# Graph-layer kernel: order of diagonal-tile uses, placement of the transposed prologue activations, ordering around the shared m1 bank, and the leaky-ReLU tail

A Trainium2 kernel in raw Bass, reviewed for correctness before it was run.

## The reference

~~~python
import numpy as np
import jax
import jax.numpy as jnp
def _softmax(x, axis=-1):
    return jax.nn.softmax(x, axis=axis)
def _gelu(x):
    return jax.nn.gelu(x, approximate=True)
def _silu(x):
    return jax.nn.silu(x)
def _sigmoid(x):
    return jax.nn.sigmoid(x)
def _layernorm(x, axis=-1, eps=1e-05):
    m = jnp.mean(x, axis=axis, keepdims=True)
    v = jnp.var(x, axis=axis, keepdims=True)
    return (x - m) / jnp.sqrt(v + eps)
def _scatter_add(tgt, idx, src, axis=0):
    return tgt.at[idx].add(src)
def _segment_sum(src, seg, n):
    return jax.ops.segment_sum(src, seg, n)
kernel_name = 'mk_adj_preln_d1_adj_r2_1d6a3f'
def setup_inputs(seed: int=0):
    np.random.seed(seed)
    _w = jnp.asarray
    def _rec_inputs():
        import jax
        import jax.numpy as jnp
        _gk = jax.random.key(seed)
        x = 0.0002141 + 1 * jax.random.normal(jax.random.fold_in(_gk, 1), (8192, 64), jnp.float32)
        _a = jax.random.bernoulli(jax.random.fold_in(_gk, 2), 0.000976562, (8192, 8192))
        _a = jnp.logical_or(_a, jnp.eye(8192, dtype=bool))
        _af = _a.astype(jnp.float32)
        _af = _af * jax.random.uniform(jax.random.fold_in(_gk, 3), (8192, 8192), jnp.float32, 0.05, 1)
        adj = _af
        return (x, adj)
    x, adj = _rec_inputs()
    def _L0_gnn_setup():
        import jax, jax.numpy as jnp
        import numpy as np
        N = 6144
        D_IN = 64
        D_OUT = 64
        BN_EPS = 1e-05
        LEAKY_SLOPE = 0.01
        def _normalize_adj(A):
            n = A.shape[0]
            idx = jnp.arange(n)
            A = A.at[idx, idx].add(1.0)
            d = jax.lax.rsqrt(A.sum(axis=1))
            return d[:, None] * A * d[None, :]
        key = jax.random.key(seed)
        k_h, k_w, k_b, k_a = jax.random.split(key, 4)
        H = jax.random.normal(k_h, (N, D_IN), dtype=jnp.float32)
        W = jax.random.normal(k_w, (D_IN, D_OUT), dtype=jnp.float32) * (1.0 / np.sqrt(D_IN))
        b = jax.random.normal(k_b, (D_OUT,), dtype=jnp.float32) * 0.01
        gamma = jnp.ones((D_OUT,), dtype=jnp.float32)
        beta = jnp.zeros((D_OUT,), dtype=jnp.float32)
        A = jax.random.uniform(k_a, (N, N), dtype=jnp.float32)
        return {'H': H, 'W': W, 'b': b, 'gamma': gamma, 'beta': beta, 'A': A}
    _L0_gnn_all = _L0_gnn_setup()
    _L0_gnn_in = {k: v for k, v in _L0_gnn_all.items() if k in ('W', 'b', 'gamma', 'beta')}
    del _L0_gnn_all
    return {'x': x, 'adj': adj, 'L0_gnn_W': _L0_gnn_in['W'], 'L0_gnn_b': _L0_gnn_in['b'], 'L0_gnn_gamma': _L0_gnn_in['gamma'], 'L0_gnn_beta': _L0_gnn_in['beta']}
def reference(x, adj, L0_gnn_W, L0_gnn_b, L0_gnn_gamma, L0_gnn_beta):
    import jax
    import jax.numpy as jnp
    def _L0_gnn_ref(H, W, b, gamma, beta, A):
        import jax, jax.numpy as jnp
        import numpy as np
        N = 6144
        D_IN = 64
        D_OUT = 64
        BN_EPS = 1e-05
        LEAKY_SLOPE = 0.01
        def _normalize_adj(A):
            n = A.shape[0]
            idx = jnp.arange(n)
            A = A.at[idx, idx].add(1.0)
            d = jax.lax.rsqrt(A.sum(axis=1))
            return d[:, None] * A * d[None, :]
        A_hat = _normalize_adj(A)
        X = H @ W + b
        out = A_hat @ X
        mean = out.mean(axis=0)
        var = out.var(axis=0)
        out = (out - mean) * jax.lax.rsqrt(var + BN_EPS) * gamma + beta
        return jax.nn.leaky_relu(out, negative_slope=LEAKY_SLOPE)
    h = jnp.maximum(_layernorm(x, axis=-1), 0.0)
    x = x + _L0_gnn_ref(h, L0_gnn_W, L0_gnn_b, L0_gnn_gamma, L0_gnn_beta, adj)
    return x
_drawn_inputs = setup_inputs
def setup_inputs(seed=0):
    import zlib
    import numpy as np
    out = dict(_drawn_inputs(seed))
    spreads = {'L0_gnn_gamma': (1.0, 0.2), 'L0_gnn_beta': (0.0, 0.1)}
    factors = {'L0_gnn_b': 22.399}
    for name, (base, spread) in spreads.items():
        noise = np.random.default_rng([zlib.crc32(name.encode()), seed]).standard_normal(out[name].shape)
        drawn = base * np.exp(spread * noise) if base else spread * noise
        out[name] = jnp.asarray(drawn.astype(out[name].dtype))
    for name, factor in factors.items():
        out[name] = (out[name] * factor).astype(out[name].dtype)
    return out
~~~

## The kernel before

This version failed with a data race:

~~~text
PsumBankConflict: PSUM bank conflict (core 0): DVE READ(m1) and the earlier Activation READ(m1) both use PSUM bank 7, partitions 0-31, and nothing orders them: the earlier instruction is Activation instruction #1053 and engine DVE is only synchronized with Activation instructions through #1052. Two engines may not access one 2048-byte PSUM bank within the same 32-partition quadrant at the same time, reads included and whether or not their bytes overlap (here partitions 0-127 on Activation and 0-127 on DVE): the bank is one single-ported RAM per partition and the hardware does not arbitrate. On trn2 the NEFF runs to completion and NRT reports TRAINIUM_NC_ERROR_TYPE_PSUM_COLLISION (NRT_EXEC_COMPLETED_WITH_ERR, code 1004), a colliding read can return corrupted data and a colliding Activation or DVE write is mostly dropped; measured for every pairing of a PE write, an Activation read or write and a DVE read or write in one block, clean across quadrants and across banks. Order the two with a semaphore wait, or put them on different banks. (neuron-cc's scheduler fences such pairs, in a pass concourse does not run; Tile serializes the accesses to each PSUM bank.)
Prior Instruction I-14753 : ACT Activation wait:S[z_tp]>=1 out=[dt.float32@z_set+3840:[[4096, 128], [1, 256]]] in=[dt.float32@m1_set:[[512, 128], [1, 256]], 0, 1, 0] func=ActivationFunctionType.Copy  update:S[z_copied]++1
[cut]
~~~

~~~python
from contextlib import ExitStack
import concourse.bass as bass
from concourse import mybir
P = 128
N = 8192
F = 64
TS = 512
G = N // TS
RB = TS // P
RING = 4
LAG = 3
KEEP_FROM = (10, 13)
CH = 8
CB = N // P // CH
LN_EPS = 1e-5
BN_EPS = 1e-5
SLOPE = 0.01
def make_schedule():
    kept = {}
    for g in range(G):
        for c in range(g + 1, G):
            if (g, c) >= KEEP_FROM:
                kept[(g, c)] = len(kept)
    steps, uses = [], []
    def use(g, c, chain, src, load):
        uses.append(dict(g=g, c=c, chain=chain, src=src, load=load, m=len(uses)))
        return uses[-1]
    loads = []
    ring_at = [0]
    arrived = {}
    def load(g, c):
        if c == g:
            target = ("diag", 0)
        elif (g, c) in kept:
            target = ("keep", kept[(g, c)])
        else:
            target = ("ring", ring_at[0] % RING)
            ring_at[0] += 1
        arrived[target] = arrived.get(target, 0) + 1
        loads.append(dict(g=g, c=c, target=target, nth=arrived[target]))
        return loads[-1]
    diag_load = {}
    keep_load = {}
    sums = {"v": 0, "a": 0}
    for g in range(G):
        pairs = min(g, G - 1 - g)
        order = []
        for i in range(pairs):
            order += [(i, "a"), (g + 1 + i, "v")]
        rest = range(2 * g + 1, G) if g < G / 2 else range(pairs, g)
        order += [(c, "va"[n % 2]) for n, c in enumerate(rest)]
        lowers = 0
        for c, by in order:
            ld = load(g, c)
            sums[by] += 1
            step = dict(kind="tile", g=g, c=c, load=ld, by=by, nth=sums[by], use=None)
            ld["sum"] = (by, sums[by])
            if (g, c) in kept:
                keep_load[(g, c)] = ld
            steps.append(step)
            if c < g:
                step["use"] = use(g, c, g, ld["target"], ld)
                ld["use"] = step["use"]
                lowers += 1
                if lowers == min(2, g):
                    dl = diag_load[g - 1]
                    at = len(steps)
                    u = use(g - 1, g - 1, g - 1, ("diag", 0), dl)
                    dl["use"] = u
                    steps.insert(at, dict(kind="use", g=g - 1, c=g - 1, load=dl, use=u))
        ld = load(g, g)
        diag_load[g] = ld
        sums["v"] += 1
        ld["sum"] = ("v", sums["v"])
        steps.append(dict(kind="diag", g=g, c=g, load=ld, by="v", nth=sums["v"], use=None))
    chain = G
    for g in (0, 14, 1, 13, 2, 12, 3, 11, 4, 10, 5, 6, 7, 8, 9):
        for n, c in enumerate(range(g + 1, G)):
            ld = keep_load[(g, c)] if (g, c) in kept else load(g, c)
            u = use(g, c, chain, ld["target"], ld)
            ld["use"] = u
            steps.append(dict(kind="use", g=g, c=c, load=ld, use=u))
            if g == 0 and n == 1:
                dl = diag_load[G - 1]
                u = use(G - 1, G - 1, G - 1, ("diag", 0), dl)
                dl["use"] = u
                steps.append(dict(kind="use", g=G - 1, c=G - 1, load=dl, use=u))
        chain += 1
    chains = {}
    for u in uses:
        chains.setdefault(u["chain"], []).append(u)
    closes = sorted(chains.values(), key=lambda us: us[-1]["m"])
    for k, us in enumerate(closes):
        for u in us:
            u["first"] = u is us[0]
            u["last"] = u is us[-1]
            u["acc"] = u["chain"] % 2
            u["ends"] = k
    return steps, uses, loads, [us[-1] for us in closes], len(kept)
def layer_kernel(nc, x, adj, w, b, gamma, beta, consts, out):
    fp32, fp32r, bf16 = mybir.dt.float32, mybir.dt.float32r, mybir.dt.bfloat16
    ACT, ALU, AX = mybir.ActivationFunctionType, mybir.AluOpType, mybir.AxisListType
    steps, uses, loads, closing, n_keep = make_schedule()
    close_at = {}
    for k, u in enumerate(closing):
        for stage in range(1, 4):
            close_at.setdefault(u["m"] + stage, []).append((stage, k))
    n_uses = len(uses)
    adj_t = adj.rearrange("(g r p) (c k) -> g c p r k", p=P, r=RB, k=TS)
    x_t = x.rearrange("(n p) f -> p n f", p=P)
    out_t = out.rearrange("(n p) f -> p n f", p=P)
    NB = N // P
    with ExitStack() as ctx:
        def sb(name, shape, dt=fp32):
            return ctx.enter_context(nc.sbuf_tensor(name, shape, dt))
        def sem(name):
            return ctx.enter_context(nc.semaphore(name))
        ring = sb("ring", [P, RING, RB, TS])
        diag = sb("diag", [P, RB, TS])
        keep = sb("keep", [P, n_keep, RB, TS])
        y = sb("y", [P, NB, F])
        z = sb("z", [P, NB * F])
        hi = sb("hi", [P, RB, TS], fp32r)
        lo = sb("lo", [P, RB, TS], fp32r)
        ysplit = sb("ysplit", [P, 2, RB, 2 * F], fp32r)
        closed = sb("closed", [P, TS])
        cst = sb("cst", [P, 2 * P + F])
        ident, half, fold = cst[:, 0:P], cst[:, P:2 * P], cst[:, 2 * P:2 * P + F]
        w2 = sb("w2", [P, 2 * F])
        bias = sb("bias", [P, F])
        gam, bet = sb("gam", [P, 1]), sb("bet", [P, 1])
        junk = sb("junk", [P, RB, TS], bf16)
        rowsum = sb("rowsum", [P, 2, RB, G])
        deg = sb("deg", [P, G, RB])
        dinv = sb("dinv", [P, G, RB])
        power = sb("power", [P, CB])
        mean, var, rstd = sb("mean", [P, CB]), sb("var", [P, CB]), sb("rstd", [P, CB])
        xc = keep[:, n_keep - 1, 0].rearrange("p (b f) -> p b f", f=F)
        sq = keep[:, n_keep - 1, 1].rearrange("p (b f) -> p b f", f=F)
        stats = sb("stats", [P, G, 6])
        mv = sb("mv", [P, 2])
        fin = sb("fin", [P, 8])
        tail_x = keep[:, 0:2].rearrange("p a r k -> p (a r k)")
        tail_o = keep[:, 2:4].rearrange("p a r k -> p (a r k)")
        h_t = closed
        tp = [ctx.enter_context(nc.psum_tensor(f"tp{j}", [P, TS], fp32)) for j in range(RB)]
        acc = [ctx.enter_context(nc.psum_tensor(f"acc{j}", [P, TS], fp32)) for j in range(2)]
        m0 = ctx.enter_context(nc.psum_tensor("m0", [P, TS], fp32))
        m1 = ctx.enter_context(nc.psum_tensor("m1", [P, TS], fp32))
        def tile(target):
            kind, n = target
            return diag[:] if kind == "diag" else (ring if kind == "ring" else keep)[:, n]
        ring_in = [sem(f"ring_in{s}") for s in range(RING)]
        keep_in = [sem(f"keep_in{s}") for s in range(n_keep)]
        diag_in = sem("diag_in")
        x_in, small_in, const_in, w_in = sem("x_in"), sem("small_in"), sem("const_in"), sem("w_in")
        w_zero = sem("w_zero")
        sums_v, sums_a = sem("sums_v"), sem("sums_a")
        diag_ready = sem("diag_ready")
        tp_ready, hi_ready, lo_ready = sem("tp_ready"), sem("hi_ready"), sem("lo_ready")
        used = sem("used")
        y_hi, y_lo = sem("y_hi"), sem("y_lo")
        chain_done = sem("chain_done")
        evacuated, folded, combined = sem("evacuated"), sem("folded"), sem("combined")
        scaled, z_tp, z_stat, z_copied = sem("scaled"), sem("z_tp"), sem("z_stat"), sem("z_copied")
        deg_ready, dinv_ready, y_ready = sem("deg_ready"), sem("dinv_ready"), sem("y_ready")
        v_step, p_step = sem("v_step"), sem("p_step")
        power_set = sem("power_set")
        xc_ready, sq_ready, var_ready, rstd_ready = sem("xc_ready"), sem("sq_ready"), sem("var_ready"), sem("rstd_ready")
        h_ready, ht_tp, ht_ready, x_mm, x_ready = sem("h_ready"), sem("ht_tp"), sem("ht_ready"), sem("x_mm"), sem("x_ready")
        xl_in = sem("xl_in")
        mv_ready, mean_mm, q_ready, var_mm, bnv_ready, bnr_ready, ab_ready = (
            sem(n) for n in ("mv_ready", "mean_mm", "q_ready", "var_mm", "bnv_ready", "bnr_ready", "ab_ready"))
        act_done, out_tp, out_ready, out_st = sem("act_done"), sem("out_tp"), sem("out_ready"), sem("out_st")
        def wait_load(eng, ld):
            kind, n = ld["target"]
            eng.wait_ge(diag_in if kind == "diag" else (ring_in if kind == "ring" else keep_in)[n], 16 * ld["nth"])
        def prologue(n, stage):
            return n // 4 if n < 4 * CH and n % 4 == stage else None
        block = ctx.enter_context(nc.Block())
        @block.sync
        def _(sp):
            sp.dma_start(z[:], x_t).then_inc(x_in, 16)
            last = {}
            for ld in loads:
                before = last.get(ld["target"])
                if before is not None:
                    if "sum" in before and before["target"][0] != "diag":
                        sp.wait_ge(sums_v if before["sum"][0] == "v" else sums_a, before["sum"][1])
                    if "use" in before:
                        sp.wait_ge(tp_ready, RB * (before["use"]["m"] + 1))
                kind, n = ld["target"]
                s = diag_in if kind == "diag" else (ring_in if kind == "ring" else keep_in)[n]
                sp.dma_start(tile(ld["target"]), adj_t[ld["g"], ld["c"]]).then_inc(s, 16)
                last[ld["target"]] = ld
            sp.wait_ge(tp_ready, RB * (1 + max(u["m"] for u in uses if u["src"][0] == "keep")))
            sp.dma_start(tail_x, x_t).then_inc(xl_in, 16)
            for t in range(CH):
                sp.wait_ge(out_ready, t + 1)
                sp.dma_start(out_t[:, CB * t:CB * (t + 1), :],
                             tail_o[:, CB * F * t:CB * F * (t + 1)]).then_inc(out_st, 16)
            sp.wait_ge(out_st, 16 * CH)
        @block.gpsimd
        def _(pool):
            nc.gpsimd.memset(power[:], -0.5).then_inc(power_set, 1)
            pool.wait_ge(power_set, 1)
            seen_groups = [0]
            def scale_group(g):
                pool.wait_ge(deg_ready, g + 1)
                nc.gpsimd.tensor_tensor(dinv[:, g], deg[:, g], power[:, 0:RB], ALU.pow).then_inc(dinv_ready, 1)
                pool.wait_ge(dinv_ready, g + 1)
                pool.wait_ge(x_ready, g // 2 + 1)
                rows = y[:, RB * g:RB * (g + 1), :]
                nc.gpsimd.tensor_tensor(rows, rows, dinv[:, g].unsqueeze(2).to_broadcast([P, RB, F]),
                                        ALU.mult).then_inc(y_ready, 1)
                pool.wait_ge(y_ready, g + 1)
            for n, step in enumerate(steps):
                t = prologue(n, 1)
                if t is not None:
                    pool.wait_ge(var_ready, t + 1)
                    nc.gpsimd.tensor_tensor(rstd[:], var[:], power[:], ALU.pow).then_inc(rstd_ready, 1)
                u = step["use"]
                if u is None:
                    continue
                m, c = u["m"], u["c"]
                if step["kind"] == "use" and c == u["g"]:
                    scale_group(c)
                if m >= 2:
                    pool.wait_ge(used, RB * (m - 1))
                rows = y[:, RB * c:RB * (c + 1), :]
                s = ysplit[:, m % 2]
                nc.gpsimd.tensor_copy(s[:, :, 0:F], rows).then_inc(y_hi, 1)
                pool.wait_ge(y_hi, m + 1)
                nc.gpsimd.tensor_tensor(s[:, :, F:2 * F], rows, s[:, :, 0:F].bitcast(fp32),
                                        ALU.subtract).then_inc(y_lo, 1)
            pool.wait_ge(bnv_ready, 1)
            nc.gpsimd.tensor_tensor(fin[:, 3:4], fin[:, 2:3], power[:, 0:1], ALU.pow).then_inc(bnr_ready, 1)
        @block.tensor
        def _(pe):
            def transposes(u, j):
                m = u["m"]
                if j == 0:
                    if u["src"][0] == "diag":
                        pe.wait_ge(diag_ready, u["g"] + 1)
                    else:
                        wait_load(pe, u["load"])
                if m >= 1:
                    pe.wait_ge(lo_ready, RB * (m - 1) + j + 1)
                for r in range(RB):
                    last = nc.tensor.transpose(tp[j][:, P * r:P * (r + 1)],
                                               tile(u["src"])[:, r, P * j:P * (j + 1)], ident)
                last.then_inc(tp_ready, 1)
            def products(u, j):
                m = u["m"]
                if j == 0:
                    pe.wait_ge(y_lo, m + 1)
                    if u["first"] and u["chain"] >= 2:
                        pe.wait_ge(evacuated, [v["chain"] for v in closing].index(u["chain"] - 2) + 1)
                pe.wait_ge(hi_ready, RB * m + j + 1)
                nc.tensor.matmul(acc[u["acc"]][:], ysplit[:, m % 2, j, :], hi[:, j, :],
                                 start=u["first"] and j == 0, stop=False)
                pe.wait_ge(lo_ready, RB * m + j + 1)
                nc.tensor.matmul(acc[u["acc"]][:], ysplit[:, m % 2, j, :], lo[:, j, :],
                                 start=False, stop=u["last"] and j == RB - 1).then_inc(used, 1)
            def close(stage, k):
                if stage == 2:
                    pe.wait_ge(evacuated, k + 1)
                    if k >= 1:
                        pe.wait_ge(combined, k)
                    else:
                        pe.wait_ge(ht_ready, CH)
                    for r in range(RB):
                        last = nc.tensor.matmul(m0[:, F * r:F * (r + 1)], closed[:, P * r:P * (r + 1)], fold,
                                                start=True, stop=True)
                    last.then_inc(folded, 1)
                if stage == 3 and k >= G - 1:
                    f = k - (G - 1)
                    pe.wait_ge(scaled, f + 1)
                    if f >= 1:
                        pe.wait_ge(z_copied, f)
                        pe.wait_ge(z_stat, f)
                    g = closing[k]["g"]
                    for r in range(2):
                        last = nc.tensor.transpose(m1[:, P * r:P * (r + 1)],
                                                   z[:, 2 * P * g + P * r:2 * P * g + P * (r + 1)], ident)
                    last.then_inc(z_tp, 1)
            pe.wait_ge(const_in, 16)
            u_done = 0
            for n, step in enumerate(steps):
                t = prologue(n, 2)
                if t is not None:
                    pe.wait_ge(h_ready, t + 1)
                    for r in range(RB):
                        last = nc.tensor.transpose(m0[:, P * r:P * (r + 1)],
                                                   xc[:, 2 * r:2 * r + 2, :].rearrange("p b f -> p (b f)"), ident)
                    last.then_inc(ht_tp, 1)
                t = prologue(n, 3)
                if t is not None:
                    if t == 0:
                        pe.wait_ge(w_in, 32)
                    pe.wait_ge(ht_ready, t + 1)
                    if t >= 1:
                        pe.wait_ge(x_ready, t)
                    for r in range(RB):
                        last = nc.tensor.matmul(m1[:, P * r:P * (r + 1)], h_t[:, P * r:P * (r + 1)], w2[:],
                                                start=True, stop=True)
                    last.then_inc(x_mm, 1)
                u = step["use"]
                if u is None:
                    continue
                for j in range(RB):
                    transposes(u, j)
                    v = RB * u["m"] + j - LAG
                    if v >= 0:
                        products(uses[v // RB], v % RB)
                for stage, k in close_at.get(u["m"], ()):
                    close(stage, k)
            for v in range(RB * n_uses - LAG, RB * n_uses):
                products(uses[v // RB], v % RB)
            for m in range(n_uses, n_uses + 3):
                for stage, k in close_at.get(m, ()):
                    close(stage, k)
            pe.wait_ge(mv_ready, 1)
            pe.wait_ge(z_copied, G)
            nc.tensor.matmul(m1[:, 0:1], half, mv[:, 0:1], start=True, stop=True).then_inc(mean_mm, 1)
            pe.wait_ge(q_ready, 1)
            nc.tensor.matmul(m0[:, 0:1], half, fin[:, 1:2], start=True, stop=True).then_inc(var_mm, 1)
            for t in range(CH):
                pe.wait_ge(act_done, t + 1)
                if t >= RB:
                    pe.wait_ge(out_ready, t - RB + 1)
                for r in range(RB):
                    at = CB * F * t + P * r
                    last = nc.tensor.transpose(tp[t % RB][:, P * r:P * (r + 1)], z[:, at:at + P], ident)
                last.then_inc(out_tp, 1)
        @block.scalar
        def _(act):
            act.dma_start(cst[:], consts).then_inc(const_in, 16)
            act.wait_ge(w_zero, 1)
            act.dma_start(w2[0:F, 0:F], w).then_inc(w_in, 16)
            act.dma_start(w2[F:P, F:P], w).then_inc(w_in, 16)
            act.dma_start(bias[:], b.unsqueeze(0).to_broadcast([P, F])).then_inc(small_in, 16)
            for s, v in ((gam, gamma), (bet, beta)):
                for half_at in (0, F):
                    act.dma_start(s[half_at:half_at + F, :], v.unsqueeze(1)).then_inc(small_in, 16)
            def close(stage, k):
                if stage == 1:
                    act.wait_ge(chain_done_value(k)[0], chain_done_value(k)[1])
                    if k >= 1:
                        act.wait_ge(folded, k)
                    else:
                        act.wait_ge(x_mm, CH)
                    nc.scalar.activation(closed[:], acc[closing[k]["acc"]][:], ACT.Copy).then_inc(evacuated, 1)
                if stage == 3 and k >= G - 1:
                    f = k - (G - 1)
                    g = closing[k]["g"]
                    act.wait_ge(z_tp, f + 1)
                    nc.scalar.activation(z[:, 2 * P * g:2 * P * (g + 1)], m1[:, 0:2 * P],
                                         ACT.Copy).then_inc(z_copied, 1)
            def chain_done_value(k):
                return used, RB * (closing[k]["m"] + 1)
            for n, step in enumerate(steps):
                u = step["use"]
                if u is not None:
                    m = u["m"]
                    for j in range(RB):
                        act.wait_ge(tp_ready, RB * m + j + 1)
                        if m >= 1:
                            act.wait_ge(used, RB * (m - 1) + j + 1)
                        nc.scalar.activation(hi[:, j, :], tp[j][:], ACT.Copy).then_inc(hi_ready, 1)
                if step["kind"] == "tile" and step["by"] == "a":
                    wait_load(act, step["load"])
                    g, c = step["g"], step["c"]
                    if g >= 2:
                        act.wait_ge(deg_ready, g - 1)
                    if step["nth"] > 1:
                        act.wait_ge(sums_a, step["nth"] - 1)
                    for r in range(RB):
                        last = nc.scalar.activation(junk[:, r, :], tile(step["load"]["target"])[:, r, :], ACT.Copy,
                                                    accum_out=rowsum[:, g % 2, r, c:c + 1])
                    last.then_inc(sums_a, 1)
                t = prologue(n, 0)
                if t is not None:
                    act.wait_ge(xc_ready, t + 1)
                    nc.scalar.activation(sq, xc, ACT.Square).then_inc(sq_ready, 1)
                t = prologue(n, 2)
                if t is not None:
                    act.wait_ge(ht_tp, t + 1)
                    if t >= 1:
                        act.wait_ge(x_mm, t)
                    nc.scalar.activation(h_t[:], m0[:], ACT.Copy).then_inc(ht_ready, 1)
                if u is not None:
                    for stage, k in close_at.get(u["m"], ()):
                        close(stage, k)
            for m in range(n_uses, n_uses + 3):
                for stage, k in close_at.get(m, ()):
                    close(stage, k)
            act.wait_ge(ab_ready, 1)
            for t in range(CH):
                part = z[:, CB * F * t:CB * F * (t + 1)]
                nc.scalar.activation(part, part, ACT.Lrelu, bias=fin[:, 6:7], scale=fin[:, 5:6],
                                     alpha=SLOPE).then_inc(act_done, 1)
        @block.vector
        def _(dve):
            nc.vector.memset(w2[:], 0.0).then_inc(w_zero, 1)
            own = [0]
            def link(ins):
                own[0] += 1
                ins.then_inc(v_step, 1)
                dve.wait_ge(v_step, own[0])
            def close(stage, k):
                g = closing[k]["g"]
                zg = z[:, 2 * P * g:2 * P * (g + 1)]
                if stage == 2:
                    dve.wait_ge(folded, k + 1)
                    if k < G - 1:
                        nc.vector.tensor_copy(zg, m0[:, 0:2 * P]).then_inc(combined, 1)
                    else:
                        f = k - (G - 1)
                        rows = zg.rearrange("p (r f) -> p r f", f=F)
                        new = m0[:, 0:2 * P].rearrange("p (r f) -> p r f", f=F)
                        by = dinv[:, g].unsqueeze(2).to_broadcast([P, RB, F])
                        if k > G - 1:
                            nc.vector.tensor_tensor(rows, new, rows, ALU.add).then_inc(combined, 1)
                            dve.wait_ge(combined, k + 1)
                            nc.vector.tensor_tensor(rows, rows, by, ALU.mult).then_inc(scaled, 1)
                        else:
                            dve.wait_ge(dinv_ready, G)
                            link(nc.vector.tensor_tensor(rows, new, by, ALU.mult))
                            dve.sem_inc(combined, 1)
                            dve.sem_inc(scaled, 1)
                if stage == 3 and k >= G - 1:
                    f = k - (G - 1)
                    dve.wait_ge(z_tp, f + 1)
                    nc.vector.bn_stats(stats[:, f, :], m1[:, 0:2 * P]).then_inc(z_stat, 1)
            for n, step in enumerate(steps):
                u = step["use"]
                if u is not None:
                    m = u["m"]
                    for j in range(RB):
                        dve.wait_ge(hi_ready, RB * m + j + 1)
                        if m >= 1:
                            dve.wait_ge(used, RB * (m - 1) + j + 1)
                        nc.vector.tensor_tensor(lo[:, j, :], tp[j][:], hi[:, j, :].bitcast(fp32),
                                                ALU.subtract).then_inc(lo_ready, 1)
                g, c = step["g"], step["c"]
                if step["kind"] == "tile" and step["by"] == "v":
                    wait_load(dve, step["load"])
                    nc.vector.tensor_reduce(rowsum[:, g % 2, :, c:c + 1], tile(step["load"]["target"]),
                                            AX.X, ALU.add).then_inc(sums_v, 1)
                if step["kind"] == "diag":
                    wait_load(dve, step["load"])
                    for r in range(RB):
                        at = diag[:, r, P * r:P * (r + 1)]
                        last = nc.vector.tensor_tensor(at, at, ident, ALU.add)
                    last.then_inc(diag_ready, 1)
                    dve.wait_ge(diag_ready, g + 1)
                    nc.vector.tensor_reduce(rowsum[:, g % 2, :, c:c + 1], diag[:], AX.X, ALU.add).then_inc(sums_v, 1)
                    dve.wait_ge(sums_v, step["nth"])
                    dve.wait_ge(sums_a, max(s["nth"] for s in steps[:n] if s["kind"] == "tile" and s["by"] == "a"))
                    nc.vector.tensor_reduce(deg[:, g].unsqueeze(2), rowsum[:, g % 2], AX.X, ALU.add).then_inc(deg_ready, 1)
                t = prologue(n, 0)
                if t is not None:
                    xs = z[:, CB * F * t:CB * F * (t + 1)].rearrange("p (b f) -> p b f", f=F)
                    if t == 0:
                        dve.wait_ge(x_in, 16)
                        dve.wait_ge(const_in, 16)
                        dve.wait_ge(small_in, 80)
                    else:
                        dve.wait_ge(ht_tp, t)
                    link(nc.vector.tensor_reduce(mean[:].unsqueeze(2), xs, AX.X, ALU.add))
                    link(nc.vector.tensor_scalar(mean[:], mean[:], 1.0 / F, None, ALU.mult))
                    nc.vector.tensor_tensor(xc, xs, mean[:].unsqueeze(2).to_broadcast([P, CB, F]),
                                            ALU.subtract).then_inc(xc_ready, 1)
                t = prologue(n, 1)
                if t is not None:
                    dve.wait_ge(sq_ready, t + 1)
                    link(nc.vector.tensor_reduce(var[:].unsqueeze(2), sq, AX.X, ALU.add))
                    nc.vector.tensor_scalar(var[:], var[:], 1.0 / F, LN_EPS, ALU.mult, ALU.add).then_inc(var_ready, 1)
                t = prologue(n, 2)
                if t is not None:
                    dve.wait_ge(rstd_ready, t + 1)
                    link(nc.vector.tensor_scalar(xc, xc, 0.0, None, ALU.max))
                    nc.vector.tensor_tensor(xc, xc, rstd[:].unsqueeze(2).to_broadcast([P, CB, F]),
                                            ALU.mult).then_inc(h_ready, 1)
                t = prologue(n, 3)
                if t is not None:
                    dve.wait_ge(x_mm, t + 1)
                    nc.vector.tensor_tensor(y[:, CB * t:CB * (t + 1), :],
                                            m1[:].rearrange("p (b f) -> p b f", f=F),
                                            bias[:].unsqueeze(1).to_broadcast([P, CB, F]), ALU.add).then_inc(x_ready, 1)
                if u is not None:
                    for stage, k in close_at.get(u["m"], ()):
                        close(stage, k)
            for m in range(n_uses, n_uses + 3):
                for stage, k in close_at.get(m, ()):
                    close(stage, k)
            dve.wait_ge(z_stat, G)
            nc.vector.bn_aggr(mv[:], stats[:].rearrange("p g s -> p (g s)")).then_inc(mv_ready, 1)
            dve.wait_ge(mean_mm, 1)
            dve.wait_ge(mv_ready, 1)
            link(nc.vector.tensor_copy(fin[:, 4:5], m1[:, 0:1]))
            link(nc.vector.tensor_tensor(fin[:, 0:1], mv[:, 0:1], fin[:, 4:5], ALU.subtract))
            link(nc.vector.tensor_tensor(fin[:, 1:2], fin[:, 0:1], fin[:, 0:1], ALU.mult))
            nc.vector.tensor_tensor(fin[:, 1:2], fin[:, 1:2], mv[:, 1:2], ALU.add).then_inc(q_ready, 1)
            dve.wait_ge(var_mm, 1)
            nc.vector.tensor_scalar(fin[:, 2:3], m0[:, 0:1], BN_EPS, None, ALU.add).then_inc(bnv_ready, 1)
            dve.wait_ge(bnr_ready, 1)
            link(nc.vector.tensor_tensor(fin[:, 5:6], fin[:, 3:4], gam[:], ALU.mult))
            link(nc.vector.tensor_tensor(fin[:, 7:8], fin[:, 4:5], fin[:, 5:6], ALU.mult))
            nc.vector.tensor_tensor(fin[:, 6:7], bet[:], fin[:, 7:8], ALU.subtract).then_inc(ab_ready, 1)
            dve.wait_ge(xl_in, 16)
            for t in range(CH):
                dve.wait_ge(out_tp, t + 1)
                span = slice(CB * F * t, CB * F * (t + 1))
                nc.vector.tensor_tensor(tail_o[:, span], tp[t % RB][:], tail_x[:, span],
                                        ALU.add).then_inc(out_ready, 1)
def kernel(x, adj, L0_gnn_W, L0_gnn_b, L0_gnn_gamma, L0_gnn_beta):
    import numpy as np
    import concourse.bacc as bacc
    from concourse.bass_utils import run_bass_kernel_spmd
    eye = np.eye(P, dtype=np.float32)
    same = np.tile(np.eye(F, dtype=np.float32), (2, 1))
    consts = np.concatenate([eye, 0.5 * np.tile(same, (1, 2)), same], axis=1)
    arrays = {"x": x, "adj": adj, "w": L0_gnn_W, "b": L0_gnn_b, "gamma": L0_gnn_gamma, "beta": L0_gnn_beta,
              "consts": consts}
    arrays = {f"{k}_dram": np.ascontiguousarray(v) for k, v in arrays.items()}
    nc = bacc.Bacc("TRN2", target_bir_lowering=False, num_devices=1)
    args = [nc.dram_tensor(k, v.shape, mybir.dt.from_np(v.dtype), kind="ExternalInput").ap()
            for k, v in arrays.items()]
    out = nc.dram_tensor("out_dram", (N, F), mybir.dt.float32, kind="ExternalOutput").ap()
    layer_kernel(nc, *args, out)
    return run_bass_kernel_spmd(nc, [arrays], core_ids=[0]).results[0]["out_dram"]
~~~

## The change

The kernel computes pre-layernorm, ReLU, a linear map, a degree-normalised adjacency product, batch norm, leaky ReLU and a residual add, with five hand-synchronised engines. The revision places each diagonal use before the first tile that needs that group's scaled rows. It also gives the prologue's transposed activations their own space in an idle kept tile, so the first chain can be evacuated while the prologue still runs. ScalarE's copy of `m1` now follows VectorE's statistics read, and leaky ReLU becomes a ScalarE affine step followed by a VectorE multiply-and-max.

~~~diff
--- before.py
+++ after.py
@@ -58,17 +58,15 @@
             if (g, c) in kept:
                 keep_load[(g, c)] = ld
             steps.append(step)
             if c < g:
+                if lowers == min(2, g - 1):
+                    dl = diag_load[g - 1]
+                    dl["use"] = use(g - 1, g - 1, g - 1, ("diag", 0), dl)
+                    steps.insert(-1, dict(kind="use", g=g - 1, c=g - 1, load=dl, use=dl["use"]))
                 step["use"] = use(g, c, g, ld["target"], ld)
                 ld["use"] = step["use"]
                 lowers += 1
-                if lowers == min(2, g):
-                    dl = diag_load[g - 1]
-                    at = len(steps)
-                    u = use(g - 1, g - 1, g - 1, ("diag", 0), dl)
-                    dl["use"] = u
-                    steps.insert(at, dict(kind="use", g=g - 1, c=g - 1, load=dl, use=u))
         ld = load(g, g)
         diag_load[g] = ld
         sums["v"] += 1
         ld["sum"] = ("v", sums["v"])
@@ -141,9 +139,9 @@
         mv = sb("mv", [P, 2])
         fin = sb("fin", [P, 8])
         tail_x = keep[:, 0:2].rearrange("p a r k -> p (a r k)")
         tail_o = keep[:, 2:4].rearrange("p a r k -> p (a r k)")
-        h_t = closed
+        h_t = keep[:, n_keep - 1, 2]
         tp = [ctx.enter_context(nc.psum_tensor(f"tp{j}", [P, TS], fp32)) for j in range(RB)]
         acc = [ctx.enter_context(nc.psum_tensor(f"acc{j}", [P, TS], fp32)) for j in range(2)]
         m0 = ctx.enter_context(nc.psum_tensor("m0", [P, TS], fp32))
         m1 = ctx.enter_context(nc.psum_tensor("m1", [P, TS], fp32))
@@ -170,9 +168,9 @@
         h_ready, ht_tp, ht_ready, x_mm, x_ready = sem("h_ready"), sem("ht_tp"), sem("ht_ready"), sem("x_mm"), sem("x_ready")
         xl_in = sem("xl_in")
         mv_ready, mean_mm, q_ready, var_mm, bnv_ready, bnr_ready, ab_ready = (
             sem(n) for n in ("mv_ready", "mean_mm", "q_ready", "var_mm", "bnv_ready", "bnr_ready", "ab_ready"))
-        act_done, out_tp, out_ready, out_st = sem("act_done"), sem("out_tp"), sem("out_ready"), sem("out_st")
+        affine, act_done, out_tp, out_ready, out_st = sem("affine"), sem("act_done"), sem("out_tp"), sem("out_ready"), sem("out_st")
         def wait_load(eng, ld):
             kind, n = ld["target"]
             eng.wait_ge(diag_in if kind == "diag" else (ring_in if kind == "ring" else keep_in)[n], 16 * ld["nth"])
         def prologue(n, stage):
@@ -214,26 +212,25 @@
                 nc.gpsimd.tensor_tensor(rows, rows, dinv[:, g].unsqueeze(2).to_broadcast([P, RB, F]),
                                         ALU.mult).then_inc(y_ready, 1)
                 pool.wait_ge(y_ready, g + 1)
             for n, step in enumerate(steps):
+                u = step["use"]
+                if u is not None:
+                    m, c = u["m"], u["c"]
+                    if c == u["g"]:
+                        scale_group(c)
+                    if m >= 2:
+                        pool.wait_ge(used, RB * (m - 1))
+                    rows = y[:, RB * c:RB * (c + 1), :]
+                    s = ysplit[:, m % 2]
+                    nc.gpsimd.tensor_copy(s[:, :, 0:F], rows).then_inc(y_hi, 1)
+                    pool.wait_ge(y_hi, m + 1)
+                    nc.gpsimd.tensor_tensor(s[:, :, F:2 * F], rows, s[:, :, 0:F].bitcast(fp32),
+                                            ALU.subtract).then_inc(y_lo, 1)
                 t = prologue(n, 1)
                 if t is not None:
                     pool.wait_ge(var_ready, t + 1)
                     nc.gpsimd.tensor_tensor(rstd[:], var[:], power[:], ALU.pow).then_inc(rstd_ready, 1)
-                u = step["use"]
-                if u is None:
-                    continue
-                m, c = u["m"], u["c"]
-                if step["kind"] == "use" and c == u["g"]:
-                    scale_group(c)
-                if m >= 2:
-                    pool.wait_ge(used, RB * (m - 1))
-                rows = y[:, RB * c:RB * (c + 1), :]
-                s = ysplit[:, m % 2]
-                nc.gpsimd.tensor_copy(s[:, :, 0:F], rows).then_inc(y_hi, 1)
-                pool.wait_ge(y_hi, m + 1)
-                nc.gpsimd.tensor_tensor(s[:, :, F:2 * F], rows, s[:, :, 0:F].bitcast(fp32),
-                                        ALU.subtract).then_inc(y_lo, 1)
             pool.wait_ge(bnv_ready, 1)
             nc.gpsimd.tensor_tensor(fin[:, 3:4], fin[:, 2:3], power[:, 0:1], ALU.pow).then_inc(bnr_ready, 1)
         @block.tensor
         def _(pe):
@@ -277,9 +274,8 @@
                     f = k - (G - 1)
                     pe.wait_ge(scaled, f + 1)
                     if f >= 1:
                         pe.wait_ge(z_copied, f)
-                        pe.wait_ge(z_stat, f)
                     g = closing[k]["g"]
                     for r in range(2):
                         last = nc.tensor.transpose(m1[:, P * r:P * (r + 1)],
                                                    z[:, 2 * P * g + P * r:2 * P * g + P * (r + 1)], ident)
@@ -347,15 +343,13 @@
                 if stage == 1:
                     act.wait_ge(chain_done_value(k)[0], chain_done_value(k)[1])
                     if k >= 1:
                         act.wait_ge(folded, k)
-                    else:
-                        act.wait_ge(x_mm, CH)
                     nc.scalar.activation(closed[:], acc[closing[k]["acc"]][:], ACT.Copy).then_inc(evacuated, 1)
                 if stage == 3 and k >= G - 1:
                     f = k - (G - 1)
                     g = closing[k]["g"]
-                    act.wait_ge(z_tp, f + 1)
+                    act.wait_ge(z_stat, f + 1)
                     nc.scalar.activation(z[:, 2 * P * g:2 * P * (g + 1)], m1[:, 0:2 * P],
                                          ACT.Copy).then_inc(z_copied, 1)
             def chain_done_value(k):
                 return used, RB * (closing[k]["m"] + 1)
@@ -387,9 +381,9 @@
                 if t is not None:
                     act.wait_ge(ht_tp, t + 1)
                     if t >= 1:
                         act.wait_ge(x_mm, t)
-                    nc.scalar.activation(h_t[:], m0[:], ACT.Copy).then_inc(ht_ready, 1)
+                    nc.scalar.activation(h_t, m0[:], ACT.Copy).then_inc(ht_ready, 1)
                 if u is not None:
                     for stage, k in close_at.get(u["m"], ()):
                         close(stage, k)
             for m in range(n_uses, n_uses + 3):
@@ -397,10 +391,10 @@
                     close(stage, k)
             act.wait_ge(ab_ready, 1)
             for t in range(CH):
                 part = z[:, CB * F * t:CB * F * (t + 1)]
-                nc.scalar.activation(part, part, ACT.Lrelu, bias=fin[:, 6:7], scale=fin[:, 5:6],
-                                     alpha=SLOPE).then_inc(act_done, 1)
+                nc.scalar.activation(part, part, ACT.Identity, bias=fin[:, 6:7],
+                                     scale=fin[:, 5:6]).then_inc(affine, 1)
         @block.vector
         def _(dve):
             nc.vector.memset(w2[:], 0.0).then_inc(w_zero, 1)
             own = [0]
@@ -508,10 +502,17 @@
             dve.wait_ge(bnr_ready, 1)
             link(nc.vector.tensor_tensor(fin[:, 5:6], fin[:, 3:4], gam[:], ALU.mult))
             link(nc.vector.tensor_tensor(fin[:, 7:8], fin[:, 4:5], fin[:, 5:6], ALU.mult))
             nc.vector.tensor_tensor(fin[:, 6:7], bet[:], fin[:, 7:8], ALU.subtract).then_inc(ab_ready, 1)
+            def leaky(t):
+                dve.wait_ge(affine, t + 1)
+                part = z[:, CB * F * t:CB * F * (t + 1)]
+                nc.vector.scalar_tensor_tensor(part, part, SLOPE, part, ALU.mult, ALU.max).then_inc(act_done, 1)
+            leaky(0)
             dve.wait_ge(xl_in, 16)
             for t in range(CH):
+                if t + 1 < CH:
+                    leaky(t + 1)
                 dve.wait_ge(out_tp, t + 1)
                 span = slice(CB * F * t, CB * F * (t + 1))
                 nc.vector.tensor_tensor(tail_o[:, span], tp[t % RB][:], tail_x[:, span],
                                         ALU.add).then_inc(out_ready, 1)
~~~

## The check

The check is the build for the chip, then a run in the instruction-level simulator with its race detector on. The run must end, and the outputs must be finite and agree with the reference within bounds. The ways it can end:

A. it passes
B. a data race: two accesses to the same memory (SBUF, PSUM or DRAM) that nothing orders, a PSUM bank conflict among them
C. a semaphore race: a wait that different increments can meet, or an increment or clear that is not ordered with a wait and can change what the wait sees
D. deadlock or hang: instructions wait on each other for ever, whether the build finds the cycle, the simulator stops, or the run times out
E. NaN or inf turns up in an output or on the way
F. wrong values: finite, but they differ from the reference by more than the check allows
G. a read of memory that was never written or still holds another tile's data, or an access out of bounds
H. the build refuses the kernel: no space, an operand or instruction that the hardware rules do not allow, or a check of the builder such as low-precision accumulation
I. the chip stops the program with an error

## The review, before the run

**Bank m1, the old failure.**
- PE writes `m1`, DVE reads it in `bn_stats` after `z_tp`, and ACT now reads it after `act.wait_ge(z_stat, f + 1)`.
- PE's next write waits `z_copied >= f`. ACT's copy f-1 ran after `bn_stats` f-1, so dropping PE's own `z_stat` wait loses nothing.
- `bn_stats` f+1 follows `z_tp`, which follows ACT's copy f. All three engines are serialised.
- ACT overwrites `z` only after PE's transposes read it, through `z_tp` and then `z_stat`.

**Schedule order.**
- In row 1, `min(2, g - 1)` is 0, so diag 0 is m=0 and (1,0) is m=1. In row 2, diag 1 (m=3) precedes (2,1) (m=4). From row 3 on, the diagonal precedes the third lower tile, c=2.
- Every use of column group c therefore follows `scale_group(c)`. The old order used (1,0) and (2,1) unscaled.
- `steps.insert(-1, ...)` lands before the tile just appended, so m stays ascending.
- (0,1) and (0,2) precede diag 15, and (0,15) follows it.

**Deadlock around the prologue.**
- Row 0 takes steps 0–15. Diag 0 is step 16, (1,0) is step 17 and (2,0) is step 33. The prologue ends at step 31.
- Chain 0 stage 1 falls at m=1 (step 17), and stage 2 at m=2 (step 33).
- A wait on `x_mm >= 8` at step 17 would hang, since later x products still need ACT. It was removed, and `closed` has no earlier user.
- PE's `ht_ready >= 8` sits at step 33, after all eight chunks.
- At step 17 Pool does its use first and then waits `var_ready >= 5`. DVE's `lo` for m=1 needs only `used <= 4`, which comes from m=0.

**h_t in keep tile 12, block 2.**
- `xc` and `sq` occupy blocks 0 and 1, so there is no overlap. ACT rewrites `h_t` after `x_mm >= t`.
- Tile (14,15) is loaded in row 14. Earlier ring loads on SP wait for `tp_ready` counts well after the last x product.

**Chains and PSUM.**
- There are 31 chains and `closing[k]` is chain k. Four `tp`, two `acc`, `m0` and `m1` make eight banks.
- Same-parity reuse waits `evacuated`. Chain 2 starts at m=2 and chain 0 is evacuated at m=1.
- Chains 16 and 17 close one use apart. At m16+2, PE folds 16 and ACT then evacuates 17. At m16+3, PE transposes 16 and folds 17, and every count needed was raised one use earlier.
- `m0` is guarded by `combined`. `tp` passes PE, ACT, DVE, PE through `tp_ready`, `hi_ready` and `lo_ready`.

**Diag buffer.** The next diagonal load waits only for PE's transposes. Preceding ring loads wait for row sums that DVE issues after reducing the old diagonal, so that read is ordered too.

**Tail.**
- ACT raises `affine` eight times, DVE raises `act_done` eight times, and PE waits t+1.
- DVE runs `leaky(t + 1)` before waiting `out_tp >= t + 1`, so PE is always fed. For t>=4 PE waits `out_ready >= t - 3`, already reachable.
- ACT's read of its own `z` copies is ordered through PE's `z_copied >= G`, then `mean_mm`, then `ab_ready`.
- `max(0.01*v, v)` is leaky ReLU for this slope.
- `tail_x` and `tail_o` reuse keep tiles 0–3 after the last kept transposes.

**Numerics.** Partition halves combine as mean(var + (mean_h − mean)²). The `hi`/`lo` split on both operands keeps the fp32r products accurate. Degrees include the added identity.

**Space and uninitialised reads.** No buffer was added, and the former version built at this size. Every `rowsum` column is written before its reduction.

**Least trusted.** The end of the kernel never ran in the former version: flat `bn_aggr`, the batch-norm arithmetic and the new `scalar_tensor_tensor`. Its counts close, but operand conventions and simulator support there lack evidence.

A 80%, B 5%, C 2%, D 3%, E 1%, F 5%, G 1%, H 2%, I 1%.

Forecast: A.

## The result

The version passed the check.

## Why

**Bank `m1`.** The earlier run decides this point. It stopped on "DVE READ(m1) and the earlier Activation READ(m1)", because both readers waited only for `z_tp`.

ACT now waits `act.wait_ge(z_stat, f + 1)`, and `bn_stats` raises `z_stat`. The round is PE write, DVE read, ACT read, next PE write. PE keeps `pe.wait_ge(z_copied, f)`. ACT's copy already follows `bn_stats`, so the removed PE wait on `z_stat` was implied. Had PE's `z_copied` wait gone instead, the order of ACT's read before PE's next write would have rested on less direct waits, such as PE's waits on `hi_ready` (not run).

**Order of diagonal uses.** `scale_group(c)` runs at the diagonal use of group c.
- The former order placed (1,0) before diagonal 0 and (2,1) before diagonal 1, so both took unscaled rows of `y`. The former run stopped on the race and shows no output values, so this comes from counting.
- Now `if lowers == min(2, g - 1)` is tested before the tile's own use is numbered. Row 1 gives diagonal 0 m=0 and (1,0) m=1. Row 2 gives (2,0) m=2, diagonal 1 m=3 and (2,1) m=4.
- `steps.insert(-1, ...)` puts the diagonal before the tile just appended, so list order agrees with m. `steps.append` there would have put m=1 before m=0 in the list (not run).

**Chain 0 inside the prologue.** Row 0 is steps 0–15. Diagonal 0 is step 16 and (1,0) is step 17. Chain 0 ends at m=0, so ACT's stage 1 comes at step 17, while the prologue runs to step 31. Two edits had to come together.
- The removed `act.wait_ge(x_mm, CH)` would stand on ACT at step 17, before ACT's step-18 copy into `h_t`. Four x products are issued by then. PE's fifth, at step 19, waits `ht_ready >= 5`, which only that step-18 copy raises. ACT would wait for PE, and PE for ACT's later copy: a hang (not run).
- Without that wait, `h_t = closed` would let the step-18 copy overwrite the evacuated chain 0 before PE folds it at step 33 (not run).

`h_t = keep[:, n_keep - 1, 2]` separates them. Thirteen tiles are kept, so this is block 2 of tile 12, beside `xc` in block 0 and `sq` in block 1. That tile is loaded only in row 14. `m0` passes from the prologue to the fold under `pe.wait_ge(ht_ready, CH)`.

**Pool order.** At step 17 Pool now serves the use before it waits `var_ready >= 5`. Up to that increment DVE has no wait on `used` above 4, which the m=0 products supply, so by count the former order would also close (not run).

**Tail.** ACT raises `affine` eight times and DVE raises `act_done` eight times. `leaky(t)` and, below the last chunk, `leaky(t + 1)` precede DVE's wait for `out_tp >= t + 1`, so DVE does not wait for a transpose whose chunk it has yet to supply. `max(0.01*v, v)` equals leaky ReLU with slope 0.01. The in-place operation has the same region as input and output.

**Not settled.** No run isolates one edit. The pass shows that together they order the accesses and keep the values within bounds. It does not show which edits were needed besides a repair of the `m1` pair, nor what the former `Lrelu` tail would have given. The error margin is not shown.

## On a chip

The pass leaves open the chip's own fp32r and ScalarE rounding and its real timing, for which no chip run is shown. The skill page on PSUM says the hardware neither arbitrates nor stalls on a shared bank and quadrant, so on a chip it is semaphore waits, `z_tp`, `z_stat` and `z_copied` among them, that keep the `m1` accesses apart.

## The review in hindsight

The forecast was right. The deciding step was to follow `m1` through a full round rather than stop at the repaired pair: "PE's next write waits `z_copied >= f`. ACT's copy f-1 ran after `bn_stats` f-1". That closed both the new ACT wait and the dropped PE wait, which by itself could look like a lost guard.

The second useful step was numbering the steps around the prologue. It showed that chain 0's evacuation moves to step 17, and so why the `x_mm` wait had to go; the same numbering explains why `h_t` had to leave `closed`. The review states the hang outright. It does not spell out the overwrite: "`closed` has no earlier user" speaks of accesses before the evacuation, not of the later copies.

It called the batch-norm end and `scalar_tensor_tensor` least trusted because the former run stopped before that part of the kernel. That was a fair reading of the evidence, and the pass covers them now. No real flaw shows in its counts.

## What to carry to other kernels

When two engines read the same PSUM bank and quadrant, check that one reader is ordered after the other's completion, by a wait on its semaphore or through another engine's waits, for example; waiting only for the producer can leave a conflict even between reads. For a later writer, check that what it waits for comes after every reader.

When a change moves an event earlier in a static schedule, recount every wait and shared buffer at its new step: a wait that was harmless later can depend on the waiter's own following instructions, and a buffer that was free later may still be in use. A run that stopped on a race says nothing about the values or the code after it.
